# A change to a kernel

A Trainium2 kernel in Tile for eight cores. Each change is traced through the code before it is run; then its result is given, and at the end why.

## The inputs

From the reference program:

~~~python
kernel_name = 'mk_macaron_d1_jaxref_r8_440fea'
~~~

The reference program's inputs, by name, type and shape, before any split over the cores:

~~~text
L0_attn_x: bfloat16 [8, 256, 256]
L0_attn_Wq: bfloat16 [256, 256]
L0_attn_bq: bfloat16 [256]
L0_attn_Wk: bfloat16 [64, 256]
L0_attn_bk: bfloat16 [64]
L0_attn_Wv: bfloat16 [64, 256]
L0_attn_bv: bfloat16 [64]
L0_attn_Wo: bfloat16 [256, 256]
L0_attn_bo: bfloat16 [256]
L0_attn_q_gain: bfloat16 [16]
L0_ffn_router_w: bfloat16 [8, 256]
L0_ffn_gate_w: bfloat16 [8, 512, 256]
L0_ffn_up_w: bfloat16 [8, 512, 256]
L0_ffn_down_w: bfloat16 [8, 256, 512]
~~~

## The kernel

This version passes the check below. Parts that the changes do not touch are left out, as marked.

~~~python
import numpy as np
import concourse.bass as bass
import concourse.tile as tile
from concourse import mybir
from concourse.masks import make_identity
BF = mybir.dt.bfloat16
F32 = mybir.dt.float32
I32 = mybir.dt.int32
ALU = mybir.AluOpType
ACT = mybir.ActivationFunctionType
AX = mybir.AxisListType
NE, I, H, S = 8, 512, 256, 256
NH, NKV, HD = 16, 4, 16
NC = 4
LN_EPS = 1e-5
RMS_EPS = 1.1920929e-07
TOP_P = 0.9
# ... lines 18 to 36 left out
class Buf:
    def __init__(self, plan, make, tag=None):
        self.plan, self.make, self.tag = plan, make, tag
        self._t = None
        self.writers, self.readers, self.users = [], [], 0
        self.held = False
# ... lines 43 to 52 left out
ORDER = ("DMA", "SEND", "PE", "DVE", "ACT", "POOL")
HOLD = 0.6
SLACK = 0.25
class Plan:
    def __init__(self, slots):
        self.ops, self.slots, self.prio = [], slots, 0
    def buf(self, make, tag=None):
        return Buf(self, make, tag)
    def op(self, eng, dur, fn, r=(), w=(), after=(), name=""):
# ... lines 62 to 64 left out
        o.fn, o.prio, o.seq, o.name = fn, self.prio, len(self.ops), name
        deps = {id(a): a for a in after}
# ... lines 67 to 72 left out
        o.deps = list(deps.values())
        o.bufs = list({id(b): b for b in (*r, *w)}.values())
        for b in o.bufs:
            b.users += 1
        for b in r:
            b.readers.append(o)
        for b in w:
            if b.readers:
                b.readers, b.writers = [], []
            b.writers.append(o)
        o.end = None
        self.ops.append(o)
# ... lines 85 to 90 stand in the diff
                d.kids.append(o)
        avail = {e: 0.0 for e in ORDER}
        pool = {e: [] for e in ORDER}
        slots = dict(self.slots)
        returns = []
        def enter(o):
            for e in o.alts or (o.eng,):
                pool[e].append(o)
        for o in self.ops:
            if o.ndep == 0:
                enter(o)
        t, done, order = 0.0, 0, []
        while done < len(self.ops):
# ... lines 104 to 107 left out
            for e in ORDER:
# ... lines 109 to 137 left out
                for b in o.bufs:
# ... lines 139 to 142 left out
                    if b.tag and b.users == 0:
                        returns.append((o.end + LAT[e], b.tag))
                for k in o.kids:
                    lat = 0.0 if (k.eng == e == "PE") else 0.12 if k.eng == e else LAT[e]
                    k.ready = max(k.ready, o.end + lat)
                    k.ndep -= 1
                    if k.ndep == 0:
                        enter(k)
            if not progress:
# ... lines 152 to 160 stand in the diff
    return sum(max(c, 8) * 0.000513 + 0.0015 for c in cols)
def dve(n, rate=1.0):
    return 0.063 + n / 960.0 / rate
def act(n):
    return 0.055 + n / 1200.0
def pl(n):
    return 0.1 + n * 0.0022
def kernel(tc, ins, outs):
    nc = tc.nc
    x_d = ins["L0_attn_x"]
    gw, uw, dw = ins["L0_ffn_gate_w"], ins["L0_ffn_up_w"], ins["L0_ffn_down_w"]
    rw = ins["L0_ffn_router_w"]
    out = outs[0]
# ... lines 174 to 185 stand in the diff
        def sb(name, shape, dt=F32):
            cnt[0] += 1
            n = f"{name}_{cnt[0]}"
            return P.buf(lambda: cp.tile(shape, dt, name=n))
        def at(name, shape, dt=F32):
            return P.buf(lambda: pa.tile(shape, dt, name=name, tag="at"), "at")
        def gu(name, shape, dt=F32):
            return P.buf(lambda: pg.tile(shape, dt, name=name, tag="gu"), "gu")
        def ff(name):
            return P.buf(lambda: fp.tile([128, 4, 128], BF, name=name, tag=name), name)
        op = P.op
        def copy(n, dst, src, r, w, name="", first="DVE", rate=2):
            eng = ("DVE", "ACT") if first == "DVE" else ("ACT", "DVE")
            cost = {"DVE": dve(n, rate), "ACT": act(n)}
            op(eng, [cost[e] for e in eng],
               lambda e: V.tensor_copy(out=dst(), in_=src()) if e == "DVE" else A.copy(out=dst(), in_=src()), r=r, w=w, name=name)
        wg_n, wu_n = [sb("wg_n", [128, 1, H], BF), sb("wg_r", [128, 3, H], BF)], [sb("wu_n", [128, 1, H], BF), sb("wu_r", [128, 3, H], BF)]
        wd_n = sb("wd_n", [128, 2, I], BF)
        xin = sb("xin", [128, 2, H], BF)
# ... lines 205 to 237 left out
        for us, buf in arrive:
            op("DMA", us - last_at, lambda: None, w=[buf])
            last_at = us
        tie = lambda: tab[:, 0:64].rearrange("p (a b) -> p a b", a=NE)
        rope = lambda: tab[:, 64:128].rearrange("p (t c) -> p t c", t=2)
        A.preload_act_table_set("exp_and_others")
# ... lines 244 to 249 stand in the diff
        op("DVE", 0.06, lambda: V.memset(mhalf[:], -0.5), w=[mhalf])
        mw = [sb(f"mw{c}", [128, 768], BF) for c in range(NC)]
        W = [cp.tile([128, NE, 768], BF, name=f"W{c}") for c in range(NC)]
        Wgu = [P.buf(None) for _ in range(NC)]
        Wd = [P.buf(None) for _ in range(NC)]
# ... lines 255 to 261 stand in the diff
            inc = cc.remote_dma_broadcast_einops(dst, src, remote_sem=sem, repeat="R p f -> S p R f")
            waits.append((sem, inc, dst))
        def flush():
            for sem, inc, dst in waits:
                cc.wait_inc(sem, inc, acquire=[dst])
            waits.clear()
        sends = []
        def prep(c, lo, hi, sem, wbufs, us):
            tp = gu("tpw", [128, 6, 128], BF)
            for k in range(lo // 256, hi // 256):
                for hc in range(2):
                    if k < 2:
                        b = (wg_n, wu_n)[k][min(c, 1)]
                        src = lambda b=b, hc=hc: b[:, max(c - 1, 0), hc * 128:(hc + 1) * 128]
                    else:
                        b = wd_n
                        src = lambda hc=hc: wd_n[:, hc, c * 128:(c + 1) * 128]
                    op("PE", 0.107, lambda k=k, hc=hc, src=src: T.transpose(tp[:, 2 * k + hc, :], src(), ident[:]),
                       r=[b, ident], w=[tp], name="tpw")
            n = hi - lo
            mwb = P.buf(None)
            copy(n, lambda: mw[c][:, lo:hi], lambda: tp[:, lo // 128:hi // 128, :].rearrange("p a b -> p (a b)"), [tp], [mwb], "mw",
                 "DVE" if c == 0 else "ACT")
            sends.append(op("POOL", 0.05, lambda: send(W[c][:, :, lo:hi], mw[c][:, lo:hi], sem), r=[mwb], after=sends[-1:], name="send"))
            o = op("SEND", us, lambda: None, after=sends[-1:], w=wbufs, name="arrive")
            return o
        op("SEND", 0.5, lambda: None)
        prep(0, 0, 512, cc.sems[NC + 2], [Wgu[0]], 3.5)
# ... lines 290 to 296 stand in the diff
        cmask = sb("cmask", [128, 4, 128], BF)
        cmaskT = sb("cmaskT", [128, 4, 128], BF)
        qpad = [sb(f"qpad{t}", [128, 4, 4, 32], BF) for t in range(2)]
        kpad = [sb(f"kpad{t}", [128, 4, 32], BF) for t in range(2)]
        vaug = [sb(f"vaug{t}", [128, 4, 17], BF) for t in range(2)]
        sqb = [sb(f"sqb{t}", [128, 20, 17]) for t in range(2)]
        def memsets():
            G.memset(cmask[:], 0.0)
            G.affine_select(out=cmask[:], in_=cmask[:], pattern=[[0, 4], [-1, 128]],
                            compare_op=ALU.is_ge, fill=-30000.0, base=0, channel_multiplier=1)
            G.memset(cmaskT[:], 0.0)
            G.affine_select(out=cmaskT[:], in_=cmaskT[:], pattern=[[0, 4], [1, 128]],
                            compare_op=ALU.is_ge, fill=-30000.0, base=0, channel_multiplier=-1)
# ... lines 310 to 316 left out
        P.prio = 0
        rwT = sb("rwT", [128, 2, 8], BF)
        tpr = at("tpr", [128, 2, 8], BF)
        def f():
            for hc in range(2):
                T.transpose(tpr[:, hc, :], rwn[:, hc * 128:(hc + 1) * 128], ident[0:8, 0:8])
        op("PE", 0.13, f, r=[rwn, ident], w=[tpr])
        op("DVE", dve(16), lambda: V.tensor_copy(out=rwT[:], in_=tpr[:]), r=[tpr], w=[rwT])
        srw = sb("srw", [128, 8])
        srp = at("srp", [128, 8])
        def f():
            for hc in range(2):
                T.matmul(srp[:], lhsT=ones[:], rhs=rwT[:, hc, :], start=(hc == 0), stop=(hc == 1))
        op("PE", 0.06, f, r=[ones, rwT], w=[srp])
        op("DVE", dve(8), lambda: V.tensor_copy(out=srw[:], in_=srp[:]), r=[srp], w=[srw])
        def newton(n, rr, r2, v, rrv, r2v, vv, gain=None):
            d = dve(n)
            op("DVE", d, lambda: V.tensor_scalar(out=rrv().bitcast(I32), in0=vv().bitcast(I32), scalar1=-0.5,
                                                 scalar2=MAGIC, op0=ALU.mult, op1=ALU.add), r=[v], w=[rr], name="nw")
            for it in range(2):
                op("DVE", d, lambda: V.tensor_tensor(out=r2v(), in0=rrv(), in1=rrv(), op=ALU.mult), r=[rr], w=[r2], name="nw")
                op("DVE", d, lambda: V.scalar_tensor_tensor(out=r2v(), in0=r2v(), scalar=-0.5, in1=vv(), op0=ALU.mult, op1=ALU.mult),
                   r=[r2, v], w=[r2], name="nw")
                if it == 1 and gain:
                    op(("POOL", "DVE"), (pl(n), d), lambda e: (G if e == "POOL" else V).tensor_tensor(out=rrv(), in0=rrv(), in1=gain[:], op=ALU.mult),
# ... lines 342 to 351 stand in the diff
                    T.transpose(tp[:, hc, :], xn[:, hc * 128:(hc + 1) * 128], ident[:])
            op("PE", pe(128, 128), f, r=[xn, ident], w=[tp], name="tpx")
            xT = sb(f"xT{tag}{t}", [128, 2, 128], BF)
            copy(256, lambda: xT[:], lambda: tp[:], [tp], [xT], "xT")
            return xT
        def ln_transposed(src, tag, t):
            st, mv, rs = sb("lnst", [128, 6]), sb("lnmv", [128, 2]), sb("lnrs", [128, 1])
            op("DVE", dve(256), lambda: V.bn_stats(out=st[:], in_=src[:]), r=[src], w=[st], name="bn")
            op("DVE", 0.08, lambda: V.bn_aggr(out=mv[:], in_=st[:]), r=[st], w=[mv])
            op("DVE", 0.065, lambda: V.tensor_scalar(out=rs[:], in0=mv[:, 1:2], scalar1=LN_EPS, scalar2=None, op0=ALU.add),
# ... lines 362 to 368 stand in the diff
            for t in range(n):
                op("ACT", 0.25, lambda t=t: A.activation(out=pr[:, t], in_=lgv()[:, t], func=ACT.Exp, bias=mx[:, t:t + 1],
                                                        scale=1.0, accum_out=sm[:, t:t + 1]), r=[lg, mx], w=[pr, sm])
            pj = lambda: pr[:].unsqueeze(2).to_broadcast([128, n, NE, NE])
# ... lines 373 to 410 stand in the diff
                for t in range(2):
                    for hc in range(2):
                        T.transpose(tp[:, t, hc, :], xin[:, t, hc * 128:(hc + 1) * 128], ident[:])
            op("PE", 0.43, f, r=[xin, ident], w=[tp], name="tpraw")
            xr = sb("xr", [128, 2, 2, 128], BF)
            copy(512, lambda: xr[:], lambda: tp[:], [tp], [xr], "xr", "ACT")
            st, mv, rs = sb("lnst1", [128, 2, 6]), sb("lnmv1", [128, 2, 2]), sb("lnrs1", [128, 2])
            r2, ve = sb("lnr2", [128, 2]), sb("lnve", [128, 2])
            for t in range(2):
                op("DVE", dve(256), lambda t=t: V.bn_stats(out=st[:, t], in_=xin[:, t, :]), r=[xin], w=[st])
            for t in range(2):
                op("DVE", 0.08, lambda t=t: V.bn_aggr(out=mv[:, t], in_=st[:, t]), r=[st], w=[mv])
            op("DVE", dve(2), lambda: V.tensor_scalar(out=ve[:], in0=mv[:, :, 1], scalar1=LN_EPS, scalar2=None, op0=ALU.add), r=[mv], w=[ve])
            newton(2, rs, r2, ve, lambda: rs[:], lambda: r2[:], lambda: ve[:])
            lg = at("lg", [128, 2, 8])
            def f():
                for t in range(2):
                    for hc in range(2):
# ... lines 429 to 442 stand in the diff
            xb = sb("xb", [128, H], BF)
            op("ACT", act(300), lambda: A.copy(out=xb[:], in_=src[:]), r=[src], w=[xb], name="xb")
            op("DVE", 0.08, lambda: V.bn_aggr(out=mv[:], in_=st[:]), r=[st], w=[mv])
            op("DVE", 0.065, lambda: V.tensor_scalar(out=rs[:], in0=mv[:, 1:2], scalar1=LN_EPS, scalar2=None, op0=ALU.add),
               r=[mv], w=[rs])
            op("POOL", 0.5, lambda: G.tensor_tensor(out=rs[:], in0=rs[:], in1=mhalf[:], op=ALU.pow), r=[rs, mhalf], w=[rs])
            tp = at("tpraw", [128, 2, 128], BF)
            def f():
                for hc in range(2):
                    T.transpose(tp[:, hc, :], xb[:, hc * 128:(hc + 1) * 128], ident[:])
            op("PE", pe(128, 128), f, r=[xb, ident], w=[tp], name="tpraw")
            xr = sb("xr", [128, 2, 128], BF)
            copy(256, lambda: xr[:], lambda: tp[:], [tp], [xr], "xr", "ACT")
            lg = at("lg", [128, 1, 8])
            def f():
                for hc in range(2):
                    T.matmul(lg[:, 0], lhsT=xr[:, hc, :], rhs=rwT[:, hc, :], start=(hc == 0), stop=(hc == 1))
            op("PE", 0.06, f, r=[xr, rwT], w=[lg], name="lg")
            ms, lt = sb("ms", [128, 1, 8]), sb("lt", [128, 1, 8])
            op("DVE", dve(8), lambda: V.tensor_scalar(out=ms[:, 0], in0=srw[:], scalar1=mv[:, 0:1], scalar2=None, op0=ALU.mult),
               r=[srw, mv], w=[ms])
# ... lines 464 to 520 stand in the diff
                        T.transpose(tp[:, hc, r, :], wq_n[:, r, hc * 128:(hc + 1) * 128], ident[:])
# ... lines 522 to 528 stand in the diff
                        T.transpose(tp2[:, hc, r, :], wo_n[:, r, hc * 128:(hc + 1) * 128], ident[:])
            op("PE", 0.27, f, r=[wo_n, ident], w=[tp2])
            op("ACT", act(512), lambda: A.copy(out=woT[:], in_=tp2[:].rearrange("p a b c -> p a (b c)")), r=[tp2], w=[woT])
            op("DVE", 0.07, lambda: V.memset(gaink[:], 4.0), w=[gaink])
            op("DVE", 0.08, lambda: V.tensor_copy(out=gaink[:, 0:16], in_=gain_bf[:]), r=[gain_bf, gaink], w=[gaink])
        def attention(src, dst, t):
            nk = t + 1
            hT = ln_transposed(src, "a", t)
            qT, qT2 = sb("qT", [128, 4, 128], BF), sb("qTm", [128, 4, 128], BF)
            qkv = at("qkv", [128, 384])
            def f():
                for hc in range(2):
                    T.matmul(qkv[:], lhsT=hT[:, hc, :], rhs=wqkvT[:, hc, :], start=(hc == 0), stop=False)
                T.matmul(qkv[:], lhsT=ones[0:1, :], rhs=bqkv[:], start=False, stop=True)
# ... lines 543 to 550 left out
            op("DVE", dve(320), lambda: V.tensor_tensor(out=ta[:], in0=qk(), in1=rp(0, 16), op=ALU.mult), r=[qkv, tab], w=[ta], name="ta")
            op("DVE", dve(340), lambda: V.tensor_reduce(out=ss[:], in_=sq[:], axis=AX.X, op=ALU.add), r=[sq], w=[ss], name="ss")
            newton(20, rr, r2, ss, lambda: rr[:], lambda: r2[:], lambda: ss[:], gaink)
            op("DVE", dve(160), lambda: V.tensor_tensor(out=tb[:, :, 0:8], in0=qk()[:, :, 8:16], in1=rp(16, 24), op=ALU.mult),
               r=[qkv, tab], w=[tb], name="tb")
            op("DVE", dve(160), lambda: V.tensor_tensor(out=tb[:, :, 8:16], in0=qk()[:, :, 0:8], in1=rp(24, 32), op=ALU.mult),
               r=[qkv, tab], w=[tb], name="tb")
            op("DVE", dve(320), lambda: V.tensor_tensor(out=ta[:], in0=ta[:], in1=tb[:], op=ALU.add), r=[ta, tb], w=[ta], name="rope")
            op("ACT", act(64), lambda: A.copy(out=vaug[t][:, :, 0:16], in_=qkv[:, 320:384].rearrange("p (a b) -> p a b", a=4)),
               r=[qkv], w=[vaug[t]], name="v")
            op("DVE", dve(64), lambda: V.tensor_tensor(out=kpad[t][:, :, 0:16], in0=ta[:, 16:20, :],
                                                      in1=rr[:, 16:20].unsqueeze(2).to_broadcast([128, 4, 16]), op=ALU.mult),
               r=[ta, rr], w=[kpad[t]], name="kpad")
            for r in range(4):
                op("DVE", dve(64), lambda r=r: V.tensor_tensor(
                    out=qpad[t][:, r, :, 0:16],
                    in0=ta[:, 0:16, :].rearrange("p (g r) d -> p r g d", g=4)[:, r],
                    in1=rr[:, 0:16].rearrange("p (g r) -> p r g", g=4)[:, r].unsqueeze(2).to_broadcast([128, 4, 16]), op=ALU.mult),
                   r=[ta, rr], w=[qpad[t]], name="qpad")
            tp = at("tpq", [128, 5, 128], BF)
            def f():
                T.transpose(tp[:, 4, :], kpad[t][:].rearrange("p a b -> p (a b)"), ident[:])
                for r in range(4):
                    T.transpose(tp[:, r, :], qpad[t][:, r].rearrange("p a b -> p (a b)"), ident[:])
            op("PE", pe(*[128] * 5), f, r=[qpad[t], kpad[t], ident], w=[tp], name="tpq")
            copy(128, lambda: kT[0][:, t * 128:(t + 1) * 128], lambda: tp[:, 4, :], [tp], [kTh[t]], "kT")
            copy(512, lambda: qT[:], lambda: tp[:, 0:4, :], [tp], [qT], "qT", "ACT")
            mx = sb("amx", [128, 4, 4])
# ... lines 579 to 585 stand in the diff
                        for j in range(nr):
                            T.matmul(sps[:, j, :], lhsT=qT[32 * g:32 * g + 32, rp_ + j, :],
                                     rhs=kT[0][32 * g:32 * g + 32, 0:nk * 128],
                                     start=False, stop=(j == nr - 1), skip_group_check=True)
                    op("PE", pe(nr * 128, 512), f, r=[qT, *kTh[:nk], cmask, ident], w=[sps], name="sps")
                    op("DVE", dve(512), lambda g=g, rp_=rp_, sps=sps: V.tensor_reduce(out=mx[:, g, rp_:rp_ + nr], in_=sps[:], axis=AX.X, op=ALU.max),
                       r=[sps], w=[mx], name="max")
            op("DVE", dve(16), lambda: V.tensor_scalar(out=qpad[t][:, :, :, 16].rearrange("p r g -> p g r"), in0=mx[:], scalar1=-1.0,
                                                      scalar2=None, op0=ALU.mult), r=[mx, qpad[t]], w=[qpad[t]], name="negmax")
            tp2 = at("tpq2", [128, 4, 128], BF)
            def f():
                for r in range(4):
                    T.transpose(tp2[:, r, :], qpad[t][:, r].rearrange("p a b -> p (a b)"), ident[:])
# ... lines 599 to 601 left out
            for g in range(4):
                for kt in reversed(range(nk)):
                    sps = at("spt", [128, 4, 128])
                    by_pe = kt == t and g >= 2
                    def f(g=g, kt=kt, sps=sps, by_pe=by_pe):
                        if by_pe:
                            T.matmul(sps[:], lhsT=ident[:], rhs=cmaskT[:], start=True, stop=False)
                        T.matmul(sps[:], lhsT=kT[0][32 * g:32 * g + 32, kt * 128:(kt + 1) * 128], rhs=qT2[32 * g:32 * g + 32],
                                 start=not by_pe, stop=True)
# ... lines 611 to 613 left out
                    if kt == t and not by_pe:
                        op("POOL", 0.58, lambda pt=pt: G.affine_select(out=pt[:], in_=pt[:], pattern=[[0, 4], [1, 128]],
                                                                      compare_op=ALU.is_ge, fill=0.0, base=0, channel_multiplier=-1),
                           r=[pt], w=[pt], name="aff")
                    pts[g, kt] = pt
            ops = at("ops", [128, 16, 17])
            for g in range(4):
                def f(g=g):
                    for r in range(4):
                        for kt in range(nk):
                            T.matmul(ops[:, 4 * g + r, :], lhsT=pts[g, kt][:, r, :], rhs=vaug[kt][:, g, :],
                                     start=(kt == 0), stop=(kt == nk - 1))
# ... lines 626 to 628 left out
            op("DVE", dve(256), lambda: V.tensor_tensor(out=on[:], in0=ops[:, :, 0:16], in1=rec[:].unsqueeze(2).to_broadcast([128, 16, 16]),
                                                       op=ALU.mult), r=[ops, rec], w=[on], name="on")
            tp3 = at("tpo", [128, 2, 128], BF)
            def f():
                for ec in range(2):
                    T.transpose(tp3[:, ec, :], on[:, ec * 8:(ec + 1) * 8, :].rearrange("p a b -> p (a b)"), ident[:])
            op("PE", pe(128, 128), f, r=[on, ident], w=[tp3], name="tpo")
            oT = sb("oT", [128, 2, 128], BF)
            copy(256, lambda: oT[:], lambda: tp3[:], [tp3], [oT], "oT")
            yps = at("yps", [128, 256])
            def f():
                T.matmul(yps[:], lhsT=ones[0:1, :], rhs=bo[:], start=True, stop=False)
                for ec in range(2):
                    T.matmul(yps[:], lhsT=oT[:, ec, :], rhs=woT[:, ec, :], start=False, stop=(ec == 1))
            op("PE", pe(256, 256, 256), f, r=[oT, woT, ones, bo], w=[yps], name="yps")
            op("DVE", dve(256), lambda: V.tensor_tensor(out=dst[:], in0=yps[:], in1=src[:], op=ALU.add), r=[yps, src], w=[dst], name="x2")
# ... lines 645 to 677 stand in the diff
        col.__exit__(None, None, None)
~~~

## The check

Each version is built for the chip and then run in the instruction-level simulator with its race detector on. The run must end, and the outputs must be finite and agree with the reference within bounds. A version can fail by a data race, a semaphore race, a deadlock, NaN or inf, wrong values, a read of memory that it has not written, or a refusal by the build. The simulator fills memory that was never written with NaN and refuses most reads of bytes that still belong to an earlier tile. Tile gives a tile its slot at its first write; tiles of one tag take their slots in the order in which the code first writes them, while other ready work may be reordered; a deadlock over slots is found when the kernel is built. The race detector takes semaphore waits and drains, with what follows from them, as order. Queue order serves between TensorE's matmuls and transposes, except in the row-tile case below; on another engine it does not order a compute instruction's write after an earlier compute instruction's read, whatever the distance. It also counts as data races, when nothing orders them, two engines on one PSUM bank and 32-partition quadrant, reads included; two matmuls from different row tiles of one tiling mode into one bank and quadrant; and two Pool instructions in which different Q7 cores both read or both write the same 16 partitions, the cores being counted from each operand's start partition. A wait on an engine's compute instruction covers its earlier compute instructions. Most reads of SBUF or PSUM bytes last written under another tensor's name are refused, padding included.

## Change 1, to the kernel above

~~~diff
--- before.py
+++ after.py
@@ -85,6 +85,7 @@
         return o
     def run(self):
         for o in self.ops:
+            o.deps = [d for d in o.deps if d.end is None]
             o.kids, o.ndep, o.ready = [], len(o.deps), 0.0
         for o in self.ops:
             for d in o.deps:
@@ -152,9 +153,9 @@
                 nxt = [a for a in avail.values() if a > t + 1e-9]
                 nxt += [o.ready for p in pool.values() for o in p if o.ready > t + 1e-9]
                 nxt += [r[0] for r in returns if r[0] > t + 1e-9]
-                assert nxt, "plan: no op can run"
+                assert nxt, ("plan: no op can run", slots, [(e, o.name, [b.tag for b in o.bufs if b.tag and not b.held]) for e in ORDER for o in pool[e]])
                 t = min(nxt)
-        self.order = order
+        self.order, self.ops = order, []
         for o in order:
             o.fn(o.eng) if o.alts else o.fn()
 def pe(*cols):
@@ -174,12 +175,12 @@
     rt = _rope_table().reshape(2, 128, 32).transpose(1, 0, 2).reshape(128, 64)
     tab_d = nc.inline_tensor(np.ascontiguousarray(np.concatenate([_tie_table(), rt], axis=1)), name="tab")
     V, A, G, T = nc.vector, nc.scalar, nc.gpsimd, nc.tensor
-    P = Plan({"gu": 4, "at": 3, "th": 6, "ub": 6, "sg": 6, "a": 6})
+    P = Plan({"gu": 3, "at": 4, "th": 6, "ub": 6, "sg": 6, "a": 6})
     with (
         tc.sbuf_pool(name="const", bufs=1) as cp,
         tc.sbuf_pool(name="ffn", bufs=6) as fp,
-        tc.psum_pool(name="gu", bufs=4) as pg,
-        tc.psum_pool(name="at", bufs=3) as pa,
+        tc.psum_pool(name="gu", bufs=3) as pg,
+        tc.psum_pool(name="at", bufs=4) as pa,
         tc.psum_pool(name="acc", bufs=1) as pacc,
     ):
         cnt = [0]
@@ -244,6 +245,16 @@
         op("ACT", 1.4, lambda: None)
         ident = sb("ident", [128, 128], BF)
         op("POOL", 1.6, lambda: make_identity(nc, ident[:]), w=[ident])
+        upper = sb("upper", [128, 128], BF)
+        slot = [sb(f"slot{k}", [128, 128], BF) for k in range(2)]
+        def f():
+            G.memset(upper[:], 1.0)
+            G.affine_select(out=upper[:], in_=upper[:], pattern=[[1, 128]], compare_op=ALU.is_gt, fill=0.0,
+                            base=0, channel_multiplier=-1)
+            for k in range(2):
+                G.iota(slot[k][:], pattern=[[1, 128]], base=1 + 128 * k, channel_multiplier=0,
+                       allow_small_or_imprecise_dtypes=True)
+        op("POOL", 1.2, f, w=[upper, *slot], after=[])
         ones = sb("ones", [128, 128], BF)
         op("DVE", 0.15, lambda: V.memset(ones[:], 1.0), w=[ones])
         mhalf = sb("mhalf", [128, 1])
@@ -255,7 +266,7 @@
         every = [cp.tile([128, 8, H], BF, name=f"every{t}") for t in range(2)]
         everyb = [P.buf(None) for _ in range(2)]
         col = tc.collective(replica_groups=[list(range(8))],
-                            shared_outs=[w[:] for w in W] + [e[:] for e in every], sems=NC + 3)
+                            shared_outs=[w[:] for w in W] + [e[:] for e in every], sems=NC + 4)
         cc = col.__enter__()
         waits = []
         def send(dst, src, sem):
@@ -290,7 +301,11 @@
         prep(0, 512, 768, cc.sems[0], [Wd[0]], 1.46)
         for c in range(1, NC):
             P.prio = 0 if c == 1 else 5
-            prep(c, 0, 768, cc.sems[c], [Wgu[c], Wd[c]], 4.4)
+            if c < NC - 1:
+                prep(c, 0, 768, cc.sems[c], [Wgu[c], Wd[c]], 4.4)
+            else:
+                prep(c, 0, 512, cc.sems[c], [Wgu[c]], 2.95)
+                prep(c, 512, 768, cc.sems[NC + 3], [Wd[c]], 1.46)
         arr = op("POOL", 0.0, flush, after=sends, name="flush")
         W_ready = arr
         P.prio = 1
@@ -342,10 +357,13 @@
                        r=[rr, gain], w=[rr], name="nwg")
                 op("DVE", d, lambda: V.scalar_tensor_tensor(out=rrv(), in0=r2v(), scalar=1.5, in1=rrv(), op0=ALU.add, op1=ALU.mult),
                    r=[r2, rr], w=[rr], name="nw")
-        def ln_apply(src, srcv, mv, mvv, rs, rsv, tag, t):
+        def normalise(src, srcv, mv, mvv, rs, rsv):
             xn = sb("xn", [128, H], BF)
             op("DVE", dve(256), lambda: V.tensor_scalar(out=xn[:], in0=srcv(), scalar1=mvv(), scalar2=rsv(),
                                                         op0=ALU.subtract, op1=ALU.mult), r=[src, mv, rs], w=[xn], name="xn")
+            return xn
+        def ln_apply(src, srcv, mv, mvv, rs, rsv, tag, t):
+            xn = normalise(src, srcv, mv, mvv, rs, rsv)
             tp = at("tpx", [128, 2, 128], BF)
             def f():
                 for hc in range(2):
@@ -362,7 +380,7 @@
                r=[mv], w=[rs])
             op("POOL", 0.5, lambda: G.tensor_tensor(out=rs[:], in0=rs[:], in1=mhalf[:], op=ALU.pow), r=[rs, mhalf], w=[rs])
             return ln_apply(src, lambda: src[:], mv, lambda: mv[:, 0:1], rs, lambda: rs[:, 0:1], tag, t)
-        def router(lg, lgv, xTs, tag, ts):
+        def router(lg, lgv, ts):
             n = len(ts)
             mx, pr, sm = sb("rmx", [128, n]), sb("pe", [128, n, 8]), sb("sm", [128, n])
             op("DVE", dve(8 * n), lambda: V.tensor_reduce(out=mx[:], in_=lgv(), axis=AX.X, op=ALU.max, negate=True), r=[lg], w=[mx])
@@ -373,38 +391,171 @@
             lj = lambda: lgv().unsqueeze(2).to_broadcast([128, n, NE, NE])
             li = lambda: lgv().unsqueeze(3).to_broadcast([128, n, NE, NE])
             df, ex, rc, thr = sb("df", [128, n, NE, NE]), sb("ex", [128, n, NE]), sb("rc", [128, n]), sb("thr", [128, n])
-            kp, wgt = sb("kp", [128, n, NE]), sb("wgt", [128, n, 8], BF)
             op("DVE", dve(64 * n), lambda: V.tensor_tensor(out=df[:], in0=lj(), in1=li(), op=ALU.subtract), r=[lg], w=[df])
             op("DVE", dve(64 * n), lambda: V.tensor_tensor(out=df[:], in0=df[:], in1=tie().unsqueeze(1).to_broadcast([128, n, NE, NE]),
                                                           op=ALU.is_gt), r=[df, tab], w=[df])
             op("DVE", dve(64 * n), lambda: V.tensor_tensor(out=df[:], in0=df[:], in1=pj(), op=ALU.mult), r=[df, pr], w=[df])
             op("DVE", dve(64 * n), lambda: V.tensor_reduce(out=ex[:], in_=df[:], axis=AX.X, op=ALU.add), r=[df], w=[ex])
+            op("DVE", dve(n), lambda: V.tensor_scalar(out=thr[:], in0=sm[:], scalar1=TOP_P, scalar2=None, op0=ALU.mult), r=[sm], w=[thr])
             op("DVE", dve(n), lambda: V.reciprocal(out=rc[:], in_=sm[:]), r=[sm], w=[rc])
-            op("DVE", dve(n), lambda: V.tensor_scalar(out=thr[:], in0=sm[:], scalar1=TOP_P, scalar2=None, op0=ALU.mult), r=[sm], w=[thr])
+            keep, wq = [], []
             for t in range(n):
-                op("DVE", 0.13, lambda t=t: V.scalar_tensor_tensor(out=kp[:, t], in0=ex[:, t], scalar=thr[:, t:t + 1],
-                                                                  in1=pr[:, t], op0=ALU.is_le, op1=ALU.mult), r=[ex, thr, pr], w=[kp])
+                k = sb("keep", [128, NE], BF)
+                op("DVE", 0.08, lambda t=t, k=k: V.tensor_scalar(out=k[:], in0=ex[:, t], scalar1=thr[:, t:t + 1], scalar2=None,
+                                                                op0=ALU.is_le), r=[ex, thr], w=[k])
+                keep.append(k)
+            late = []
             for t in range(n):
-                op("DVE", 0.13, lambda t=t: V.tensor_scalar(out=wgt[:, t], in0=kp[:, t], scalar1=rc[:, t:t + 1], scalar2=0.25,
-                                                           op0=ALU.mult, op1=ALU.mult), r=[kp, rc], w=[wgt])
-            res = []
-            for t in range(n):
-                xw = [sb(f"xw{tag}{ts[t]}", [128, 4, 2, 128], BF) for _ in range(2)]
-                for eh in range(2):
-                    wps = at("wps", [128, 4, 128])
-                    def f(t=t, eh=eh, wps=wps):
+                w_ = sb("wq", [128, NE])
+                kp = sb("kp", [128, NE])
+                def g(t=t, w_=w_, kp=kp):
+                    op("DVE", 0.08, lambda: V.scalar_tensor_tensor(out=kp[:], in0=ex[:, t], scalar=thr[:, t:t + 1], in1=pr[:, t],
+                                                                  op0=ALU.is_le, op1=ALU.mult), r=[ex, thr, pr], w=[kp])
+                    op("DVE", 0.08, lambda: V.tensor_scalar(out=w_[:], in0=kp[:], scalar1=rc[:, t:t + 1], scalar2=0.25,
+                                                           op0=ALU.mult, op1=ALU.mult), r=[kp, rc], w=[w_])
+                late.append(g)
+                wq.append(w_)
+            return keep, wq, late
+        Pt = [[sb(f"P{t}{eh}", [128, 4, 128], BF) for eh in range(2)] for t in range(2)]
+        Pw = [[sb(f"Pw{t}{eh}", [128, 4, 128], BF) for eh in range(2)] for t in range(2)]
+        PT = [sb(f"PT{eh}", [128, 4, 2, 128], BF) for eh in range(2)]
+        xg = [[sb(f"xg{eh}{hc}", [128, 4, 128], BF) for hc in range(2)] for eh in range(2)]
+        ysb = [sb(f"ysb{e}", [128, H], BF) for e in range(NE)]
+        def positions(keep, t, prev):
+            ps = at("pos", [128, NE])
+            def f():
+                T.matmul(ps[:], lhsT=upper[:], rhs=keep[:], start=True, stop=prev is None)
+                if prev is not None:
+                    T.matmul(ps[:], lhsT=ones[:], rhs=prev[:], start=False, stop=True)
+            op("PE", 0.08, f, r=[upper, keep, ones] + ([prev] if prev is not None else []), w=[ps], name="pos")
+            v = sb("v", [128, NE])
+            op("DVE", 0.08, lambda: V.scalar_tensor_tensor(out=v[:], in0=ps[:], scalar=1.0, in1=keep[:], op0=ALU.add, op1=ALU.mult),
+               r=[ps, keep], w=[v], name="v")
+            return v
+        def overflow_flag(keep):
+            ps = at("cnt", [1, NE])
+            def f():
+                for t in range(2):
+                    T.matmul(ps[:], lhsT=ones[:, 0:1], rhs=keep[t][:], start=(t == 0), stop=(t == 1))
+            op("PE", 0.08, f, r=[ones, *keep], w=[ps], name="cnt")
+            m, fl = sb("cmax", [1, 1]), sb("flag", [1, 1], I32)
+            op("DVE", 0.08, lambda: V.tensor_reduce(out=m[:], in_=ps[:], axis=AX.X, op=ALU.max), r=[ps], w=[m])
+            op("DVE", 0.08, lambda: V.tensor_scalar(out=fl[:], in0=m[:], scalar1=128.5, scalar2=None, op0=ALU.is_gt), r=[m], w=[fl])
+            return fl
+        def one_hot(v, t, k):
+            for eh in range(2):
+                def f(eh=eh):
+                    for j in range(4):
+                        V.tensor_scalar(out=Pt[t][eh][:, j, :], in0=slot[k][:], scalar1=v[:, eh * 4 + j:eh * 4 + j + 1], scalar2=None,
+                                        op0=ALU.is_equal)
+                op("DVE", 0.4, f, r=[v, slot[k]], w=[Pt[t][eh]], name="P")
+        def one_hot_weighted(v, wq, t, k):
+            for eh in range(2):
+                def f(eh=eh):
+                    for j in range(4):
+                        e = eh * 4 + j
+                        V.tensor_scalar(out=Pw[t][eh][:, j, :], in0=slot[k][:], scalar1=v[:, e:e + 1], scalar2=wq[:, e:e + 1],
+                                        op0=ALU.is_equal, op1=ALU.mult)
+                op("DVE", 0.4, f, r=[v, wq, slot[k]], w=[Pw[t][eh]], name="Pw")
+        def gather_tokens(xn):
+            for eh in range(2):
+                for hc in range(2):
+                    ps = gu("xgp", [128, 512])
+                    def f(eh=eh, hc=hc, ps=ps):
+                        for t in range(2):
+                            T.matmul(ps[:], lhsT=xn[t][:, hc * 128:(hc + 1) * 128], rhs=Pt[t][eh][:].rearrange("p a b -> p (a b)"),
+                                     start=(t == 0), stop=(t == 1))
+                    op("PE", pe(512, 512), f, r=[*xn, Pt[0][eh], Pt[1][eh]], w=[ps], name="gat")
+                    copy(512, lambda eh=eh, hc=hc: xg[eh][hc][:].rearrange("p a b -> p (a b)"), lambda ps=ps: ps[:], [ps], [xg[eh][hc]], "xg",
+                         "ACT" if hc == 0 else "DVE", 1)
+        def transpose_weights():
+            for eh in range(2):
+                tp = gu("tpP", [128, 4, 2, 128], BF)
+                for t in range(2):
+                    def f(eh=eh, t=t, tp=tp):
                         for j in range(4):
-                            e = eh * 4 + j
-                            T.matmul(wps[:, j, :], lhsT=wgt[:, t, e:e + 1].to_broadcast([128, 128]), rhs=ident[:],
-                                     start=True, stop=True)
-                    op("PE", pe(*[128] * 4), f, r=[wgt, ident], w=[wps], name="wps")
-                    wb = sb("wb", [128, 4, 128], BF)
-                    copy(512, lambda wb=wb: wb[:], lambda wps=wps: wps[:], [wps], [wb], "wb", "ACT", 1)
-                    op("DVE", dve(1024, 2), lambda t=t, eh=eh, xw=xw, wb=wb: V.tensor_tensor(
-                        out=xw[eh][:], in0=xTs[t][:].unsqueeze(1).to_broadcast([128, 4, 2, 128]),
-                        in1=wb[:].unsqueeze(2).to_broadcast([128, 4, 2, 128]), op=ALU.mult), r=[xTs[t], wb], w=[xw[eh]], name="xw")
-                res.append((xTs[t], xw))
-            return res
+                            T.transpose(tp[:, j, t, :], Pw[t][eh][:, j, :], ident[:])
+                    op("PE", pe(*[128] * 4), f, r=[Pw[t][eh], ident], w=[tp], name="tpP")
+                copy(1024, lambda eh=eh: PT[eh][:], lambda tp=tp: tp[:], [tp], [PT[eh]], "PT")
+        acc_t = {}
+        class Experts:
+            def __init__(self, tag, major):
+                self.tag = tag
+                self.accb = P.buf(None)
+                self.y = {}
+                self.count = [0] * NE
+                self.first = True
+                self.scattered = 0
+                for unit in major:
+                    self.unit(unit)
+            def unit(self, unit):
+                g, u = gu("g", [128, 4, 128]), gu("u", [128, 4, 128])
+                th, ub, sg, a = ff("th"), ff("ub"), ff("sg"), ff("a")
+                cs = sorted({c for e, c in unit})
+                ehs = sorted({e // 4 for e, c in unit})
+                src = [xg[eh][hc] for eh in ehs for hc in range(2)]
+                def mm(dst, off):
+                    for j, (e, c) in enumerate(unit):
+                        for hc in range(2):
+                            T.matmul(dst[:, j, :], lhsT=W[c][:, e, off + hc * 128:off + (hc + 1) * 128],
+                                     rhs=xg[e // 4][hc][:, e % 4, :], start=(hc == 0), stop=(hc == 1))
+                wr = [Wgu[c] for c in cs]
+                op("PE", pe(*[128] * 8), lambda: mm(g, 0), r=wr + src, w=[g], after=[W_ready], name="g")
+                op("ACT", act(512), lambda: A.activation(out=th[:], in_=g[:], func=ACT.Tanh, scale=0.5), r=[g], w=[th], name="th")
+                op("PE", pe(*[128] * 8), lambda: mm(u, 256), r=wr + src, w=[u], name="u")
+                copy(512, lambda: ub[:], lambda: u[:], [u], [ub], "ub", "ACT", 1)
+                op("DVE", dve(512), lambda: V.scalar_tensor_tensor(out=sg[:], in0=th[:], scalar=1.0, in1=g[:],
+                                                                   op0=ALU.add, op1=ALU.mult), r=[th, g], w=[sg], name="sg")
+                op(("DVE", "POOL"), (dve(512, 2), 1.12), lambda e: (V if e == "DVE" else G).tensor_tensor(out=a[:], in0=sg[:], in1=ub[:], op=ALU.mult),
+                   r=[sg, ub], w=[a], name="a")
+                pairs = sorted({e // 2 for e, c in unit})
+                for p in pairs:
+                    if p not in self.y:
+                        self.y[p] = at("y", [128, 2, H])
+                def down():
+                    for j, (e, c) in enumerate(unit):
+                        k = self.count[e]
+                        self.count[e] += 1
+                        T.matmul(self.y[e // 2][:, e % 2, :], lhsT=a[:, j, :], rhs=W[c][:, e, 512:768],
+                                 start=(k == 0 and self.count[e ^ 1] == 0), stop=(k == NC - 1), skip_group_check=True)
+                op("PE", pe(*[256] * 4), down, r=[a] + [Wd[c] for c in cs], w=[self.y[p] for p in pairs], name="down")
+                for e, c in unit:
+                    self.left = getattr(self, "left", [NC] * NE)
+                    self.left[e] -= 1
+                    if self.left[e] == 0:
+                        self.finish(e)
+            def finish(self, e):
+                y = self.y[e // 2]
+                copy(256, lambda: ysb[e][:], lambda: y[:, e % 2, :], [y], [ysb[e]], "ysb", "ACT" if e % 2 else "DVE", 1)
+                self.scattered += 1
+                last = self.scattered == NE
+                def f():
+                    if self.tag not in acc_t:
+                        acc_t[self.tag] = pacc.tile([128, 2, 256], F32, name="acc" + self.tag, tag="acc")
+                    for t in range(2):
+                        T.matmul(acc_t[self.tag][:, t, :], lhsT=PT[e // 4][:, e % 4, t, :], rhs=ysb[e][:],
+                                 start=self.first, stop=last, skip_group_check=True)
+                        self.first = False
+                op("PE", pe(256, 256), f, r=[PT[e // 4], ysb[e]], w=[self.accb], name="scat")
+            def add(self, src, srcv, dst, dstv, t):
+                op("DVE", dve(256), lambda: V.tensor_tensor(out=dstv(), in0=acc_t[self.tag][:, t, :], in1=srcv(), op=ALU.add),
+                   r=[self.accb, src], w=[dst], name=f"fin{self.tag}{t}")
+        CHUNKED = [[(eh * 4 + j, c) for j in range(4)] for c in range(NC) for eh in range(2)]
+        BY_EXPERT = [[(e, c) for c in range(NC)] for e in range(NE)]
+        def overflow(tag, flag, vs, wqs, xn, res):
+            over = nc.values_load(flag[0:1, 0:1], min_val=0, max_val=1)
+            with tc.If(over > 0):
+                P.prio = 0
+                for t in range(2):
+                    one_hot(vs[t], t, 1)
+                gather_tokens(xn)
+                for t in range(2):
+                    one_hot_weighted(vs[t], wqs[t], t, 1)
+                transpose_weights()
+                ex = Experts(tag, BY_EXPERT)
+                for t in range(2):
+                    ex.add(res[t], lambda t=t: res[t][:], res[t], lambda t=t: res[t][:], t)
+                P.run()
         def ffn1_pre():
             tp = at("tpraw", [128, 2, 2, 128], BF)
             def f():
@@ -429,14 +580,14 @@
                         T.matmul(lg[:, t], lhsT=xr[:, t, hc, :], rhs=rwT[:, hc, :], start=(hc == 0), stop=(hc == 1))
             op("PE", 0.12, f, r=[xr, rwT], w=[lg], name="lg")
             lt = sb("lt", [128, 2, 8])
-            xTs = [ln_apply(xin, lambda t=t: xin[:, t, :], mv, lambda t=t: mv[:, t, 0:1], rs, lambda t=t: rs[:, t:t + 1], "f1", t)
-                   for t in range(2)]
+            xn = [normalise(xin, lambda t=t: xin[:, t, :], mv, lambda t=t: mv[:, t, 0:1], rs, lambda t=t: rs[:, t:t + 1])
+                  for t in range(2)]
             op("DVE", dve(16), lambda: V.tensor_tensor(out=lt[:], in0=srw[:].unsqueeze(1).to_broadcast([128, 2, 8]),
                                                       in1=mv[:, :, 0:1].to_broadcast([128, 2, 8]), op=ALU.mult), r=[srw, mv], w=[lt])
             op("DVE", dve(16), lambda: V.tensor_tensor(out=lt[:], in0=lg[:], in1=lt[:], op=ALU.subtract), r=[lg, lt], w=[lt])
             op("DVE", dve(16), lambda: V.tensor_tensor(out=lt[:], in0=lt[:], in1=rs[:].unsqueeze(2).to_broadcast([128, 2, 8]),
                                                       op=ALU.mult), r=[lt, rs], w=[lt])
-            return router(lt, lambda: lt[:], xTs, "f1", (0, 1))
+            return xn, router(lt, lambda: lt[:], (0, 1))
         def ffn2_pre(src, t):
             st, mv, rs = sb("lnst", [128, 6]), sb("lnmv", [128, 2]), sb("lnrs", [128, 1])
             op("DVE", dve(256), lambda: V.bn_stats(out=st[:], in_=src[:]), r=[src], w=[st], name="bn")
@@ -464,57 +615,16 @@
             op("DVE", dve(8), lambda: V.tensor_tensor(out=lt[:], in0=lg[:], in1=ms[:], op=ALU.subtract), r=[lg, ms], w=[lt])
             op("DVE", dve(8), lambda: V.tensor_scalar(out=lt[:], in0=lt[:], scalar1=rs[:, 0:1], scalar2=None, op0=ALU.mult),
                r=[lt, rs], w=[lt])
-            xT = ln_apply(src, lambda: src[:], mv, lambda: mv[:, 0:1], rs, lambda: rs[:, 0:1], "f2", t)
-            return router(lt, lambda: lt[:], [xT], "f2", (t,))[0]
-        acc_t = {}
-        class Ffn:
-            def __init__(self, tag):
-                self.tag = tag
-                self.bufs = [P.buf(None) for _ in range(2)]
-                self.first = True
-                self.left = [2 * NC, 2 * NC]
-            def down(self, a, t, c, eh):
-                if self.tag not in acc_t:
-                    acc_t[self.tag] = pacc.tile([128, 2, 256], F32, name="acc" + self.tag, tag="acc")
-                acc = acc_t[self.tag]
-                self.left[t] -= 1
-                for j in range(4):
-                    T.matmul(acc[:, t, :], lhsT=a[:, j, :], rhs=W[c][:, eh * 4 + j, 512:768],
-                             start=self.first, stop=(self.left[t] == 0 and j == 3), skip_group_check=True)
-                    self.first = False
-            def unit(self, pre, t, c, eh, after=()):
-                xT, xw = pre
-                g, u = gu("g", [128, 4, 128]), gu("u", [128, 4, 128])
-                th, ub, sg, a = ff("th"), ff("ub"), ff("sg"), ff("a")
-                def f():
-                    for j in range(4):
-                        for hc in range(2):
-                            T.matmul(g[:, j, :], lhsT=W[c][:, eh * 4 + j, hc * 128:(hc + 1) * 128],
-                                     rhs=xT[:, hc, :], start=(hc == 0), stop=(hc == 1))
-                op("PE", pe(*[128] * 8), f, r=[Wgu[c], xT], w=[g], after=after, name=f"g{self.tag}{t}{c}{eh}")
-                op("ACT", act(512), lambda: A.activation(out=th[:], in_=g[:], func=ACT.Tanh, scale=0.5), r=[g], w=[th], name="th")
-                def f():
-                    for j in range(4):
-                        for hc in range(2):
-                            T.matmul(u[:, j, :], lhsT=W[c][:, eh * 4 + j, 256 + hc * 128:256 + (hc + 1) * 128],
-                                     rhs=xw[eh][:, j, hc, :], start=(hc == 0), stop=(hc == 1))
-                op("PE", pe(*[128] * 8), f, r=[Wgu[c], xw[eh]], w=[u], name="u")
-                copy(512, lambda: ub[:], lambda: u[:], [u], [ub], "ub", "ACT", 1)
-                op("DVE", dve(512), lambda: V.scalar_tensor_tensor(out=sg[:], in0=th[:], scalar=1.0, in1=g[:],
-                                                                   op0=ALU.add, op1=ALU.mult), r=[th, g], w=[sg], name="sg")
-                op(("DVE", "POOL"), (dve(512, 2), 1.12), lambda e: (V if e == "DVE" else G).tensor_tensor(out=a[:], in0=sg[:], in1=ub[:], op=ALU.mult),
-                   r=[sg, ub], w=[a], name="a")
-                op("PE", pe(*[256] * 4), lambda: self.down(a, t, c, eh), r=[a, Wd[c]], w=[self.bufs[t]], name="down")
-            def finish(self, src, srcv, dst, t):
-                op("DVE", dve(256), lambda: V.tensor_tensor(out=dst[:], in0=acc_t[self.tag][:, t, :], in1=srcv(), op=ALU.add),
-                   r=[self.bufs[t], src], w=[dst], name=f"fin{self.tag}{t}")
+            xn = normalise(src, lambda: src[:], mv, lambda: mv[:, 0:1], rs, lambda: rs[:, 0:1])
+            keep, wq, late = router(lt, lambda: lt[:], (t,))
+            return xn, keep[0], wq[0], late[0]
         kT = [sb("kT", [128, 256], BF)]
         kTh = [P.buf(None) for _ in range(2)]
         wqkvT = sb("wqkvT", [128, 2, 384], BF)
         woT = sb("woT", [128, 2, 256], BF)
         gaink = sb("gaink", [128, 20])
         def attn_weights():
-            tp = at("tpwa", [128, 2, 3, 128], BF)
+            tp = gu("tpwa", [128, 2, 3, 128], BF)
             def f():
                 for hc in range(2):
                     for r in range(2):
@@ -522,7 +632,7 @@
                     T.transpose(tp[:, hc, 2, :], wkv_n[:, hc * 128:(hc + 1) * 128], ident[:])
             op("PE", 0.4, f, r=[wq_n, wkv_n, ident], w=[tp])
             op("ACT", act(768), lambda: A.copy(out=wqkvT[:], in_=tp[:].rearrange("p a b c -> p a (b c)")), r=[tp], w=[wqkvT])
-            tp2 = at("tpwo", [128, 2, 2, 128], BF)
+            tp2 = gu("tpwo", [128, 2, 2, 128], BF)
             def f():
                 for hc in range(2):
                     for r in range(2):
@@ -579,7 +689,7 @@
             nr = 4 // nk
             for g in range(4):
                 for rp_ in range(0, 4, nr):
-                    sps = at("sps", [128, nr, nk * 128])
+                    sps = gu("sps", [128, nr, nk * 128])
                     def f(g=g, rp_=rp_, sps=sps):
                         T.matmul(sps[:, :, t * 128:(t + 1) * 128], lhsT=ident[:], rhs=cmask[:, 0:nr, :],
                                  start=True, stop=False, skip_group_check=True)
@@ -645,33 +755,62 @@
         x1 = [sb(f"x1_{t}", [128, H]) for t in range(2)]
         x2 = [sb(f"x2_{t}", [128, H]) for t in range(2)]
         mine = [sb(f"mine{t}", [128, H], BF) for t in range(2)]
-        pre1 = ffn1_pre()
-        f1, f2 = Ffn("f1"), Ffn("f2")
-        arrived = [W_ready]
-        P.prio = 10
-        attn_weights()
-        for t in range(2):
-            P.prio = 10 + 20 * t
-            for c in range(NC):
-                for eh in range(2):
-                    f1.unit(pre1[t], t, c, eh, arrived)
-            f1.finish(xin, lambda t=t: xin[:, t, :], x1[t], t)
-        P.prio = 20
-        attention(x1[0], x2[0], 0)
-        pre20 = ffn2_pre(x2[0], 0)
-        P.prio = 31
-        attention(x1[1], x2[1], 1)
-        pre21 = ffn2_pre(x2[1], 1)
-        def gather(t):
+        def send_out(t):
             op("POOL", 0.05, lambda: (send(every[t][:], mine[t][:], cc.sems[NC + t]), flush()), r=[mine[t]], name="gather")
-        for t, pre in ((0, pre20), (1, pre21)):
-            P.prio = 40 + t
-            for c in range(NC):
-                for eh in range(2):
-                    f2.unit(pre, t, c, eh, [] if t else [f1_last for f1_last in f1.bufs[1].readers])
-            f2.finish(x2[t], lambda t=t: x2[t][:], mine[t], t)
-            gather(t)
         with tc.manual_schedule(engines={mybir.EngineType.PE, mybir.EngineType.Activation, mybir.EngineType.DVE, mybir.EngineType.Pool}):
+            P.prio = 0
+            xn, (keep, wq, late) = ffn1_pre()
+            v = [positions(keep[t], t, keep[0] if t else None) for t in range(2)]
+            for t in range(2):
+                one_hot(v[t], t, 0)
+            gather_tokens(xn)
+            P.prio = 1
+            for g in late:
+                g()
+            for t in range(2):
+                one_hot_weighted(v[t], wq[t], t, 0)
+            P.prio = 2
+            transpose_weights()
+            flag = overflow_flag(keep)
+            x32 = [sb(f"x32_{t}", [128, H]) for t in range(2)]
+            for t in range(2):
+                op("POOL", 0.6, lambda t=t: G.tensor_copy(out=x32[t][:], in_=xin[:, t, :]), r=[xin], w=[x32[t]], after=[W_ready])
+            P.prio = 10
+            f1 = Experts("f1", CHUNKED)
+            P.prio = 12
+            attn_weights()
+            P.run()
+            overflow("o1", flag, v, wq, xn, x32)
+            P.prio = 20
+            for t in range(2):
+                f1.add(x32[t], lambda t=t: x32[t][:], x1[t], lambda t=t: x1[t][:], t)
+            pre = []
+            for t in range(2):
+                P.prio = 20 + t
+                attention(x1[t], x2[t], t)
+                pre.append(ffn2_pre(x2[t], t))
+            xn, keep, wq, late = zip(*pre)
+            v = []
+            for t in range(2):
+                P.prio = 20 + t
+                v.append(positions(keep[t], t, keep[0] if t else None))
+                one_hot(v[t], t, 0)
+            gather_tokens(xn)
+            P.prio = 23
+            for g in late:
+                g()
+            for t in range(2):
+                one_hot_weighted(v[t], wq[t], t, 0)
+            P.prio = 31
+            transpose_weights()
+            flag = overflow_flag(keep)
+            P.prio = 30
+            f2 = Experts("f2", BY_EXPERT)
+            P.run()
+            overflow("o2", flag, v, wq, xn, x2)
+            for t in range(2):
+                f2.add(x2[t], lambda t=t: x2[t][:], mine[t], lambda t=t: mine[t][:], t)
+                send_out(t)
             P.run()
         for t in range(2):
             nc.sync.dma_start(out=out[:, t * 128:(t + 1) * 128, :].rearrange("r p h -> p r h"), in_=every[t][:])
~~~

### Trace

1. Hunks in order.
- `Plan.run`: drops deps whose `end` is set. The assert gains a message, and `self.ops` is emptied after each run, so the plan can run several times.
- Slots: `gu` goes from 4 to 3 and `at` from 3 to 4; the PSUM pools match.
- New `upper` and `slot[0..1]`, written on Pool.
- Semaphores go from `NC + 3` to `NC + 4`; chunk 3 is sent in two parts.
- `normalise` is split off; the router now returns `keep`, `wq`, `late`.
- New `positions`, `overflow_flag`, one-hot, gather and `transpose_weights`; buffers `Pt, Pw, PT, xg, ysb`.
- `Experts` replaces `Ffn`: tag `at` for `y`, tag `acc` for the scatter sum.
- `overflow` runs a second `Experts` inside `tc.If`.
- `attn_weights` and `sps` tiles move from `at` to `gu`.
- The main sequence is now run, `overflow("o1")`, `f1.add`, attention, run, `overflow("o2")`, `f2.add`, run.

2. Does repeated `run` leave dangling deps? At the first `P.run()` all ops get an `end` and `self.ops` becomes `[]`. In the second, `o.deps = [d for d in o.deps if d.end is None]` keeps only ops of the present run, and these get their `kids` in the first loop. Tagged buffers (`g`, `u`, `th`, `y`, `pos`) have all their users inside one run, so resetting `slots` matches them. What crosses runs is untagged: `xn`, `v`, `accb`. Consistent.

3. PSUM size: 3 + 4 + 1 = 8 banks of 2 KiB. `y` is `[128, 2, 256]` fp32 = 2048 bytes; `tpP` is `[128,4,2,128]` bf16 = 2048; `xgp` 2048; `tpwa` 2·3·128·2 = 1536; `sps` is nr·nk·128 = 512 fp32 = 2048. Each fits one bank.

4. New constants. `upper` gets memset and then `affine_select`, keeping column > row: an exclusive prefix count. `slot[0]` holds 1..128 and `slot[1]` 129..256, integers exact in bf16. Both are SBUF on Pool, and `w=[upper, *slot]` covers them. For t = 1, `positions` adds `ones` against `keep[0]`, all written first. The first read of every name follows its writer.

5. Semaphores: indices 0..3 for chunks, NC, NC+1 for `every`, NC+2 for chunk 0's first part, and now NC+3 = 7 for chunk 3's down part. `NC + 4` = 8 covers 0..7. Each index is used by one send, so no wait can be met by another send's increments.

6. Is `u` able to read `W` before `flush`? The `g` op has `after=[W_ready]`, while `u` lists only `wr + src`. `Wgu[c]` comes from an "arrive" op in the plan, and `src` is `xg`, which comes after the whole router and gather. Whether a `u` is planned before the flush turns on selection lines that are left out. It remains a possibility only.

7. Accumulation flags in `down`. CHUNKED, first unit c=0, eh=0: e=0 has k=0 and `count[1] == 0`, so start is True and clears the bank. e=1 has k=0 but count[0]=1, so start is False and its columns are overwritten with the bits clear. e=2 starts pair 1's own bank. A middle unit, c=2: k=2, no start. Last, c=3: k=3, stop. In BY_EXPERT, e=0's unit gives k=0..3 with one start; e=1's unit has count[0]=4 and no start. That fits the Trainium skill's PSUM page, which lets one first matmul clear the bank provided the groups use disjoint columns. The sums come out right.

8. Slots of `at` in the first run: CHUNKED keeps pairs 0..3 open together, four `y` tiles in four slots. Ops that also need `at` (`pos`, `lg`, `tpraw`) precede the units by data. `cnt` may come later, but nothing on the way to a `y` needs it; it can wait for a `y` copy. `gu` with three: g1, u1, g2 fit, u1 leaves by its copy to `ub`, g1 by `sg`. No cycle is visible there.

9. Next, `acc`. The scatter op makes it: `pacc.tile([128, 2, 256], F32, name="acc" + self.tag, tag="acc")`, from a pool with `bufs=1`. So `accf1`, `acco1`, `accf2`, `acco2` all share a single slot, in order of first write. The planner does not know this tag: `self.accb = P.buf(None)` has none, so its own assert cannot object.

10. Who releases `accf1`? Its first write is f1's first scatter, in the first `P.run()`. Its readers are the two ops of `f1.add`, `in0=acc_t[self.tag][:, t, :]`. Those ops are created after `overflow("o1", ...)` returns and are emitted by the later `P.run()`.

11. What lies between? `overflow` opens `tc.If(over > 0)`, builds `Experts("o1", BY_EXPERT)` and calls `P.run()` inside the block. Its first scatter finds "o1" not in `acc_t`, makes `acco1` and writes it. That first write needs the one slot of `acc`, still held by `accf1`. Python traces the body whatever the flag's value will be, so the inputs do not matter.

12. Can the release be moved forward? A tile is released only after all its accessors, and `f1.add` reads `accf1`. Those reads stand after the If, whose contents are scheduled as a discrete unit; on DVE, under `manual_schedule`, they stand after the block's own DVE work. The block in turn contains the scatter that waits for the slot, and `ex.add` rewrites `x32[t]`, which `f1.add` then reads as `srcv()`. So `f1.add` must follow the block, and the block must follow `f1.add`. The cycle closes.

13. The same shape recurs: `accf2` is read by `f2.add` after `overflow("o2")`, which writes `acco2`. In the passing code `accf1` is read by both `finish` ops before f2's first `down`, so one slot served there; the new order removes that.

14. Remaining operands: `values_load` reads `flag`, an int32 SBUF tile written by DVE before it; `cnt` is `[1, 8]` in PSUM from a one-column stationary operand; DVE ops take at most one PSUM tensor. The Pool alternative for `a` reads SBUF `sg` and `ub` only. Nothing illegal appears.

15. Weighing: the `acc` cycle holds on every schedule and for all data, and is met while slots are assigned in the build, before any simulated access; step 6 would show only in the simulator. The forecast is a deadlock over the single `acc` slot, found in the build.

Verdict before the run: it deadlocks (chance of passing: 7 in 100).

### Result

The version deadlocked.

~~~text
concourse.bass_interp.DeadlockException: Deadlock detected!
Tile acco1_895 (needed by I-735, BassTileConditionalBlock from kernel.py::547) is waiting for a slot of tag 'acc' of pool 'acc' (bufs=1); all of that tag's slots are held by accf1_684.
If the tiles on a line above must be live at the same time, raise bufs= for their tag or give some of them another tag.
Core 0, ins I-1076, InstTensorTensor from kernel.py::541 deadlocked waiting for instruction I-1073, InstTensorTensor from kernel.py::541 to complete in instruction I-1076
Core 0, ins I-1076, InstTensorTensor from kernel.py::541 deadlocked waiting for instruction I-735, BassTileConditionalBlock from kernel.py::547 to start in instruction I-1076
Core 0, ins I-1078, InstTensorTensor from kernel.py::541 deadlocked waiting for instruction I-1074, InstTensorTensor from kernel.py::541 to complete in instruction I-1078
Core 0, ins I-1080, InstBNStats from kernel.py::377 deadlocked waiting for instruction I-1076, InstTensorTensor from kernel.py::541 to complete in instruction I-1080
Core 0, ins I-1080, InstBNStats from kernel.py::377 deadlocked waiting for instruction I-1078, InstTensorTensor from kernel.py::541 to start in instruction I-1080
Core 0, ins I-1082, InstBNStatsAggregate from kernel.py::378 deadlocked waiting for instruction I-1080, InstBNStats from kernel.py::377 to complete in instruction I-1082
Core 0, ins I-1084, InstTensorScalarPtr from kernel.py::379 deadlocked waiting for instruction I-1082, InstBNStatsAggregate from kernel.py::378 to complete in instruction I-1084
Core 0, ins I-1086, InstBNStats from concourse/kernels/
~~~

## Trying a fix

Steps 9 to 13 found it. `acco1_895`, needed by the conditional block I-735, waits for the one slot held by `accf1_684`, whose readers I-1076 and I-1078 (`f1.add`) wait for the block and its adds. The repair drains `accf1` and `accf2` before their blocks, since PSUM has no spare bank.

~~~diff
--- before.py
+++ after.py
@@ -778,11 +778,10 @@
             P.prio = 10
             f1 = Experts("f1", CHUNKED)
+            for t in range(2):
+                f1.add(x32[t], lambda t=t: x32[t][:], x1[t], lambda t=t: x1[t][:], t)
             P.prio = 12
             attn_weights()
             P.run()
-            overflow("o1", flag, v, wq, xn, x32)
-            P.prio = 20
-            for t in range(2):
-                f1.add(x32[t], lambda t=t: x32[t][:], x1[t], lambda t=t: x1[t][:], t)
+            overflow("o1", flag, v, wq, xn, x1)
             pre = []
             for t in range(2):
@@ -807,8 +806,10 @@
             P.prio = 30
             f2 = Experts("f2", BY_EXPERT)
+            for t in range(2):
+                f2.add(x2[t], lambda t=t: x2[t][:], x2[t], lambda t=t: x2[t][:], t)
             P.run()
             overflow("o2", flag, v, wq, xn, x2)
             for t in range(2):
-                f2.add(x2[t], lambda t=t: x2[t][:], mine[t], lambda t=t: mine[t][:], t)
+                op("DVE", dve(256), lambda t=t: V.tensor_copy(out=mine[t][:], in_=x2[t][:]), r=[x2[t]], w=[mine[t]], name="mine")
                 send_out(t)
             P.run()
~~~

Both readers of `accf1` and of `accf2` now stand before the block that needs the slot, and `ex.add` inside each block reads its own accumulator, so the slot passes along in program order. The sums stay in fp32 in `x1` and `x2`, with one rounding into `mine`. PSUM remains at eight banks. The conditional blocks and the flush question of step 6 have not been simulated and may hide a second fault, but a pass is more likely. Chance of passing: 66 in 100.

The patched version passed the check.

The pass confirms the single-slot cause and that adding first into `x1` and `x2` cures the fault; the patched version was not run on a chip. The `accf2` hunk was not tested alone. Both conditional blocks are built whatever the flag's value, but the printed result does not show whether the simulated run entered either of them, so the pass need not bear on the values computed inside. The patch adds a DVE copy of `x2` into `mine` per token tile, and the f2 adds no longer write `mine` directly. After its two Pool copies `x32` is now only read, so those copies could be dropped by reading `xin`, as `finish` did; that was not run.

## Why change 1 failed

A slot is passed on only after the last accessor of the tile that holds it, and a conditional block is scheduled as one unit. A tile written before the block and still accessed after it, by accesses that cannot be moved ahead of the block, therefore cannot give its slot to a tile first written inside the block. The message shows the whole block I-735 waiting for the slot, and the pool's `bufs=1` leaves no other. Before the change no block stood between the last `down` of f1 and its `finish` ops, which came before f2's first `down`.

On a chip. The build stops while the instructions are being ordered, so no program exists and nothing reaches a chip.

The trace in hindsight. The forecast was right. Steps 9 to 12 decided it, and they hold.

One detail of step 1 is wrong: the assert already had the message `"plan: no op can run"`, and the change only extends it. Recounted: 3 + 4 + 1 = 8 banks, semaphore indices 0 to 7, `tpwa` 1536 bytes. Step 8 sketched only the opening of the `gu` sequence and covered the first run, not the overflow runs; the patched version keeps those slot counts and passes.

Step 6 rested on left-out selection lines. The patched version leaves that `u` op unchanged and passes, so it was no fault for the check. The second instance in step 13, `acco2` against `accf2`, was never run by itself: the message names only the first pair, and the patch removes both.

To carry over. When a conditional block first writes a tile of some tag, count the tiles of that tag that are written before the block and still accessed after it, by accesses that cannot be moved ahead of the block. They hold their slots throughout, and the remaining slots must be enough for the block; with `bufs=1` one such tile leaves none. A planner that gives the buffer no tag cannot report the conflict. Here a tag alone would not have helped either, since each `run` starts again from `slots = dict(self.slots)`.
